# A change to a kernel

A Trainium2 kernel in raw Bass. Each change is traced through the code before it is run; then its result is given, and at the end why.

## The inputs

The reference program's inputs, by name, type and shape:

~~~text
x: float32 [8, 256, 256]
ctx_1024: float32 [8, 256, 256]
mask_1x1xSxS2_ik0: int32 [1, 1, 256, 256]
L0_xattn_Wq: float32 [256, 256]
L0_xattn_bq: float32 [256]
L0_xattn_Wk: float32 [256, 256]
L0_xattn_bk: float32 [256]
L0_xattn_Wv: float32 [256, 256]
L0_xattn_bv: float32 [256]
L0_xattn_Wo: float32 [256, 256]
L0_xattn_bo: float32 [256]
L0_ffn_gate_w: float32 [256, 8]
L0_ffn_w1: float32 [8, 256, 512]
L0_ffn_b1: float32 [8, 512]
L0_ffn_ln1_g: float32 [8, 512]
L0_ffn_ln1_b: float32 [8, 512]
L0_ffn_w2: float32 [8, 512, 256]
L0_ffn_b2: float32 [8, 256]
L0_ffn_ln_g: float32 [256]
L0_ffn_ln_b: float32 [256]
L1_xattn_Wq: float32 [256, 256]
L1_xattn_Wk: float32 [256, 256]
L1_xattn_Wv: float32 [256, 256]
L1_xattn_Wu: float32 [256, 256]
L1_xattn_bu: float32 [256]
L1_ffn_wg: float32 [32, 256]
L1_ffn_w1: float32 [32, 256, 256]
L1_ffn_w2: float32 [32, 256, 256]
L1_ffn_w3: float32 [32, 256, 256]
L1_ffn_sw1: float32 [256, 256]
L1_ffn_sw2: float32 [256, 256]
L1_ffn_sw3: float32 [256, 256]
~~~

## The kernel

This version passes the check below. Parts that the changes do not touch are left out, as marked.

~~~python
import numpy as np
import concourse.bass as bass
from concourse import mybir
from contextlib import ExitStack
fp32 = mybir.dt.float32
fp32r = mybir.dt.float32r
bf16 = mybir.dt.bfloat16
int32 = mybir.dt.int32
ALU = mybir.AluOpType
ACT = mybir.ActivationFunctionType
AX = mybir.AxisListType
P = 128
B, S, D = 8, 256, 256
N = B * S
NT = N // P
TB = S // P
KT = D // P
H, DH = 16, 16
HV = 32
# ... lines 20 to 26 stand in the diff
CHOOSE = 10
TILES0 = N * K0 // P + E0 - 1 + 1
E1, K1, H1 = 32, 4, 256
G1, LG1 = 8, 4
GE1 = E1 // G1
HT1 = H1 // P
CAP = int(1.25 * N * K1 / E1)
SLOTS1 = E1 * CAP
SLOT_TILES = [(s, min(P, CAP - s)) for s in range(0, CAP, P)]
class Program:
    def __init__(self, nc, dram):
        self.nc = nc
        self.dram = dram
        self.sems = {}
        self.stack = ExitStack()
        self.lasting = ExitStack()
        self.top = 16640
        self.limit = 229344
    def sem(self, name):
        if name not in self.sems:
            self.sems[name] = self.stack.enter_context(self.nc.semaphore(name))
        return self.sems[name]
    def pool_dma_sem(self, name):
        return self.lasting.enter_context(self.nc.semaphore(name))
    def renew_semaphores(self):
        sems = list(self.sems.values())
        def clear(engine, n):
            for sem in sems[n::5]:
                engine.sem_clear(sem)
        with self.nc.Block() as block:
            @block.sync
            def _(sp):
                clear(sp, 0)
            @block.tensor
            def _(pe):
                clear(pe, 1)
            @block.scalar
            def _(act):
                clear(act, 2)
            @block.vector
            def _(dve):
                clear(dve, 3)
            @block.gpsimd
            def _(pool):
                clear(pool, 4)
        self.stack.close()
        self.sems = {}
    def sb(self, name, shape, dtype):
        size = int(np.prod(shape[1:])) * (2 if dtype == bf16 else 4)
        at = self.top
        self.top = (at + size + 31) // 32 * 32
        assert self.top <= self.limit, (name, self.top)
        return self.nc.alloc_sbuf_tensor_at(name, shape, dtype, offset=at)
    def scratch(self, name, shape, dtype):
        return self.nc.dram_tensor(name, shape, dtype, kind="Internal").ap()
def across_partitions(ap, n):
    return bass.AP(ap.tensor, ap.offset, [[0, P], [1, n]])
def load_constants(p):
    nc, d = p.nc, p.dram
    c = {}
    c["x"] = p.sb("x_res", [P, NT, D], fp32)
    for l in (0, 1):
        for w in ("q", "k", "v", "o"):
            c[f"w{w}{l}"] = p.sb(f"w{w}{l}", [P, KT, D], fp32)
    for n in ("bq0", "bk0"):
        c[n] = p.sb(n, [P, KT], fp32)
    for n in ("bv0", "bo0", "bo1"):
        c[n] = p.sb(n, [P, D], fp32)
    c["ident"] = p.sb("ident", [P, P], fp32)
    c["identb"] = p.sb("identb", [P, P], bf16)
    c["mask_qk"] = p.sb("mask_qk", [P, TB, S], bf16)
    c["mask_kq"] = p.sb("mask_kq", [P, TB, S], bf16)
    c["minus_half"] = p.sb("minus_half", [P, NT], fp32)
    c["zero_row"] = p.sb("zero_row", [P, D], fp32)
    c["stats"] = p.sb("x_stats", [P, NT, 6], fp32)
    c["kv_loaded"], c["x_loaded"], made = p.sem("kv_weights_loaded"), p.sem("x_loaded"), p.sem("constants_made")
    ident_zero = p.sem("identity_zeroed")
    with nc.Block() as block:
        @block.sync
        def _(sp):
# ... lines 107 to 125 left out
class KeysAndValues:
# ... lines 127 to 149 left out
    def begin_dve(self, dve):
        for u in (0, 1):
            self.nc.vector.memset(self.vv[u][:, :, :, DH:DH + 1], 1.0).then_inc(self.ones, 1)
            self.nc.vector.memset(self.vv[u][:, :, :, DH + 1:HV], 0.0).then_inc(self.ones, 1)
# ... lines 154 to 193 left out
    def low(self, dve, b, u):
# ... lines 195 to 206 left out
        for t in range(TB):
            heads = self.ps_v[u][:, t].rearrange("p (h e) -> p h e", h=H)
            if self.l == 0:
                ins = nc.vector.tensor_tensor(self.vv[u][:, t, :, 0:DH], heads,
                                              c["bv0"][:].rearrange("p (h e) -> p h e", h=H), ALU.add)
            else:
                ins = nc.vector.tensor_copy(self.vv[u][:, t, :, 0:DH], heads)
# ... lines 214 to 313 left out
def first_projections(p, c):
# ... lines 315 to 321 left out
    with nc.Block() as block:
# ... lines 323 to 351 left out
        def _(dve):
            kv.begin_dve(dve)
            q.begin_dve(dve)
            dve.wait_ge(c["x_loaded"], 16)
            for t in range(NT):
                nc.vector.bn_stats(c["stats"][:, t], c["x"][:, t]).then_inc(x_stats, 1)
            dve.wait_ge(x_stats, NT)
            q.aggregate(dve, range(NT))
            dve.wait_ge(q_loaded, 32)
            nc.vector.tensor_scalar(c["wq0"][:], c["wq0"][:], DH ** -0.5, None, ALU.mult).then_inc(scaled, 1)
            nc.vector.tensor_scalar(c["bq0"][:], c["bq0"][:], DH ** -0.5, None, ALU.mult).then_inc(scaled, 1)
            dve.wait_ge(scaled, 2)
            dve.wait_ge(q.rstd_done, 1)
            in_steps(dve, B, [(0, on(dve, q.norm)), (0, on(dve, kv.low)), (2, on(dve, q.low))])
            dve.wait_ge(rest_loaded, 16 * 9)
            for n, m in enumerate(("mask_qk", "mask_kq")):
                nc.vector.tensor_scalar(c[m][:], raw[:, n], 0, NEG, ALU.is_equal, ALU.mult).then_inc(scaled, 1)
            nc.vector.tensor_scalar(c["wq1"][:], c["wq1"][:], D ** -0.5, None, ALU.mult).then_inc(scaled, 1)
            dve.wait_ge(scaled, 5)
    q.psum.close()
    kv.psum.close()
def attention(p, c, l, R, fill):
    nc = p.nc
    masked = l == 0
    start = p.top
    KS = [p.sb(f"k_stack{l}{u}", [STACK, H, S], fp32r) for u in (0, 1)]
    QS = [p.sb(f"q_stack{l}{u}", [STACK, H, S], fp32r) for u in (0, 1)]
    V = [p.sb(f"v{l}{u}", [P, TB, H, HV], fp32) for u in (0, 1)]
    NMAX = [p.sb(f"neg_max{l}{u}", [P, TB, H], fp32) for u in (0, 1)]
    MT = p.sb(f"neg_max_t{l}", [H, 2, S], fp32r)
    NP = 4
    PT = p.sb(f"probs{l}", [P, NP, TB, S], fp32)
    VT = p.sb(f"mixed_t{l}", [P, 2, S], fp32)
    RINV = p.sb(f"rinv{l}", [P, TB, H], fp32)
    O = p.sb(f"attn{l}", [P, TB, D], fp32)
    OT = p.sb(f"attn_t{l}", [P, KT, S], fp32)
    p.top = start
    psum = ExitStack()
    ps_s = [psum.enter_context(nc.psum_tensor(f"ps_s{l}{u}", [P, 2, S], fp32)) for u in (0, 1)]
    ps_p = [psum.enter_context(nc.psum_tensor(f"ps_p{l}{u}", [P, TB, S], fp32)) for u in (0, 1)]
    ps_v = psum.enter_context(nc.psum_tensor(f"ps_vt{l}", [P, 512], fp32))
    ps_o = psum.enter_context(nc.psum_tensor(f"ps_o{l}", [P, TB, 512], fp32))
    ps_m = psum.enter_context(nc.psum_tensor(f"ps_m{l}", [P, 512], fp32))
    ps_y = ps_o[:, 0].rearrange("p (t d) -> p t d", t=TB)
    md = p.scratch(f"md{l}", [B, 2, H, S], fp32)
    X = c["x"]
    first_set, stacks_set = p.sem(f"first_stacks_set{l}"), p.sem(f"stacks_set{l}")
    loaded = [[p.sem(f"kqv_loaded{l}{u}{part}") for part in (0, 1)] for u in (0, 1)]
    scored = p.sem(f"scored{l}")
    reduced = p.sem(f"max_reduced{l}")
    max_turned = p.sem(f"max_turned{l}")
    max_split = p.sem(f"max_split{l}")
    max_stored, max_loaded = p.sem(f"max_stored{l}"), p.sem(f"max_loaded{l}")
    shifted = p.sem(f"scores_shifted{l}")
    probs_done = p.sem(f"probs_done{l}")
    mixed = p.sem(f"values_mixed{l}")
    o_scaled, o_turned, ot_copied = p.sem(f"o_scaled{l}"), p.sem(f"o_turned{l}"), p.sem(f"ot_copied{l}")
    vt_copied, vt_turned = p.sem(f"vt_copied{l}"), p.sem(f"vt_turned{l}")
    y_done, x_added, bias_added = p.sem(f"y_done{l}"), p.sem(f"x_added{l}"), p.sem(f"bias_added{l}")
    LOADS = 7 * 16
    HH = H // 2
    G = H // HQ
    UNITS = (1, 1, 2, 1, 2, 1, 2, 2, 2, 2, 0, 0, 0, 0, 0, 0)
    assert sum(UNITS) == H and sum(UNITS[:6]) == HH
    TURN_MAXIMA = 10
    TURN_MIXED = {10: 0, 12: 1, 14: 2}
    TURN_LAST, NORMALISE, TURN_O, COPY_O, PROJECT, ADD = 1, 2, 5, 6, 7, 8
    R_TURN, R_COPY, R_LOGITS, R_EXP, R_NORM, R_COUNT, R_PLACE = 0, 1, 2, 4, 12, 14, 14
    R_CHOOSE = {6: (0,), 7: (1, 2), 8: (3, 4), 9: (5, 6), 10: (7, 8), 11: (9,)}
    def units(h):
        return range(sum(UNITS[:h]), sum(UNITS[:h + 1]))
    def exists(b, ahead):
        return not isinstance(b, int) or 0 <= b + ahead < B
    def each_batch(engine, f):
        f(0, 0)
        f(1, 1)
        with engine.Fori(0, B // 2 - 2) as i:
            f(i * 2 + 2, 0)
            f(i * 2 + 3, 1)
        f(B - 2, 0)
        f(B - 1, 1)
    with nc.Block() as block:
# ... lines 434 to 445 stand in the diff
                    R.keep_turned(pool, b - 2)
                if exists(b, 0):
                    for t in range(TB):
                        at = X[:, bass.ds(b * TB + t, 1), :].rearrange("p o d -> p (o d)")
                        nc.gpsimd.tensor_tensor(at, at, c[f"bo{l}"][:], ALU.add).then_inc(bias_added, 1)
                if exists(b, -1):
                    R.invert(pool, b - 1)
                    if l == 0:
                        R.keep_xn(pool, b - 1, 1 - u)
                if exists(b, -2) and l == 1:
                    R.scatter(pool, b - 2, u)
            each_batch(pool, batch)
            batch(B, 0)
            if l == 1:
                R.keep_turned(pool, B - 1)
                pool.wait_ge(R.xt_kept, B + 1)
            else:
                pool.wait_ge(R.xn_kept, B + 2)
        @block.sync
        def _(sp):
            def load(b, u, part):
                sp.wait_ge(mixed, b * H + (part + 1) * HH)
                heads = slice(part * HH, (part + 1) * HH)
                for name, buf, parts in (("kd", KS[u], (0, 1, 0)), ("qd", QS[u], (0, 0, 1))):
                    for row, hl in enumerate(parts):
                        src = c[f"{name}{l}"][hl, :, bass.ds(b * S, S)].rearrange("(h e) t -> e h t", h=H)
                        sp.dma_start(buf[row * DH:(row + 1) * DH, heads].bitcast(fp32), src[:, heads])\
                            .then_inc(loaded[u][part], 16)
                sp.dma_start(V[u][:, :, heads],
                             c[f"vd{l}"][bass.ds(b * S, S), :].rearrange("(t p) (h e) -> p t h e", p=P, h=H)[:, :, heads])\
                    .then_inc(loaded[u][part], 16)
            def maxima(b, u):
                sp.wait_ge(max_split, b * 2 + 2)
                sp.dma_start(md[bass.ds(b, 1)].rearrange("o a h t -> h (o a) t"), MT[:].bitcast(fp32)).then_inc(max_stored, 16)
                sp.wait_ge(max_stored, b * 16 + 16)
# ... lines 481 to 490 stand in the diff
                if exists(b, 1):
                    load(b + 1, 1 - u, 1)
                if exists(b, 2):
                    load(b + 2, u, 0)
                if exists(b, 1):
                    maxima(b + 1, 1 - u)
                if fill:
                    fill(sp, b)
            each_batch(sp, batch)
            if fill:
                sp.wait_ge(c["filled"], B * c["FILLS"] * 16)
        @block.tensor
        def _(pe):
            pe.sem_inc(mixed, 2 * H)
            pe.sem_inc(vt_turned, 2)
            def score(b, u, n):
                if n % HH == 0:
                    pe.wait_ge(loaded[u][n // HH], (use_of(b, u) + 1) * LOADS)
                pe.wait_ge(reduced, b * H + n + 1)
# ... lines 510 to 516 stand in the diff
                last.then_inc(scored, 1)
            def turn_maxima(b, u):
                pe.wait_ge(reduced, b * H + H + 2)
                for qt in range(TB):
                    last = nc.tensor.transpose(ps_m[0:H, qt * P:(qt + 1) * P], NMAX[u][:, qt], c["ident"][:])
                last.then_inc(max_turned, 1)
            def shift(b, u, h):
                pe.wait_ge(probs_done, b * H + h + 1)
                for kt in range(TB):
                    last = nc.tensor.matmul(ps_p[h % 2][:, kt], KS[u][:, h, kt * P:(kt + 1) * P], QS[u][:, h],
                                            start=True, stop=not masked)
                    if masked:
                        last = nc.tensor.matmul(ps_p[h % 2][:, kt], c["identb"][:], c["mask_kq"][:, kt],
                                                start=False, stop=True)
                last.then_inc(shifted, 1)
            def mix(b, u, h):
                pe.wait_ge(probs_done, b * H + h + 3)
                if h % HQ == 0:
                    pe.wait_ge(vt_copied, b * G + h // HQ + 1)
                rows = ps_v[h % HQ * HV:(h % HQ + 1) * HV, 0:S]
                for kt in range(TB):
                    last = nc.tensor.matmul(rows, V[u][:, kt, h], PT[:, h % NP, kt], start=kt == 0, stop=kt == TB - 1)
                last.then_inc(mixed, 1)
            def turn_mixed(b, g):
                pe.wait_ge(vt_copied, b * G + g + 2)
                if g == 0:
                    pe.wait_ge(o_scaled, b + 1)
                    pe.wait_ge(x_added, b + 1)
                for qt in range(TB):
                    last = nc.tensor.transpose(ps_o[:, qt, g * P:(g + 1) * P], VT[:, g % 2, qt * P:(qt + 1) * P], c["ident"][:])
                last.then_inc(vt_turned, 1)
            def turn_o(b):
                pe.wait_ge(o_scaled, b + 2)
                if isinstance(b, int) and b == 0:
                    pe.wait_ge(max_split, b * 2 + 4)
                for k in range(KT):
                    for t in range(TB):
                        last = nc.tensor.transpose(ps_m[:, k * S + t * P:k * S + (t + 1) * P], O[:, t, k * P:(k + 1) * P],
                                                   c["ident"][:])
                last.then_inc(o_turned, 1)
            def project(b):
                pe.wait_ge(ot_copied, b + 1)
                for t in range(TB):
                    for k in range(KT):
                        last = nc.tensor.matmul(ps_y[:, t], OT[:, k, t * P:(t + 1) * P], c[f"wo{l}"][:, k],
                                                start=k == 0, stop=k == KT - 1)
                last.then_inc(y_done, 1)
            R.begin_pe(pe)
# ... lines 565 to 571 stand in the diff
                    shift(b, u, h)
                    if exists(b, 1):
                        for n in units(h):
                            score(b + 1, 1 - u, n)
                    if h >= 1:
                        mix(b, u, h - 1)
                    elif exists(b, -1):
                        mix(b - 1, 1 - u, H - 1)
                    if exists(b, 1) and h == TURN_MAXIMA:
                        turn_maxima(b + 1, 1 - u)
                    if exists(b, -2):
                        if h == R_TURN:
                            R.turn(pe, b - 2, u, ps_m)
                        if h == R_LOGITS:
                            R.logits(pe, b - 2, ps_m)
                        if h == R_COUNT:
                            if exists(b, 1):
                                pe.wait_ge(max_split, b * 2 + 4)
                            R.count(pe, b - 2, ps_m)
                    if exists(b, -1):
                        if h == TURN_LAST:
                            turn_mixed(b - 1, G - 1)
                        if h == TURN_O:
                            if exists(b, -2):
                                pe.wait_ge(R.exp_done, b * TB)
                            turn_o(b - 1)
                        if h == PROJECT:
                            project(b - 1)
                    if h in TURN_MIXED:
                        turn_mixed(b, TURN_MIXED[h])
            each_batch(pe, batch)
            mix(B - 1, (B - 1) % 2, H - 1)
            turn_mixed(B - 1, G - 1)
            R.turn(pe, B - 2, 0, ps_m)
            R.logits(pe, B - 2, ps_m)
            pe.wait_ge(R.exp_done, B * TB)
            turn_o(B - 1)
            project(B - 1)
            R.count(pe, B - 2, ps_m)
            R.turn(pe, B - 1, 1, ps_m)
            R.logits(pe, B - 1, ps_m)
            pe.wait_ge(R.exp_done, (B + 1) * TB)
            R.count(pe, B - 1, ps_m)
        @block.vector
        def _(dve):
            dve.sem_inc(reduced, 2)
            dve.sem_inc(o_scaled, 1)
            dve.sem_inc(x_added, 1)
            def reduce(b, u, n):
                dve.wait_ge(scored, b * H + n + 1)
                hp = 2 * (n // 2)
                nc.vector.tensor_reduce(NMAX[u][:, n % 2, hp:hp + 2], ps_s[n % 2][:], AX.X, ALU.max,
                                        negate=True).then_inc(reduced, 1)
            def split_maxima(b):
                dve.wait_ge(max_turned, b + 1)
                if exists(b, -1):
                    dve.wait_ge(max_stored, b * 16)
                rows = ps_m[0:H, 0:S]
                nc.vector.tensor_copy(MT[:, 0], rows).then_inc(max_split, 1)
                dve.wait_ge(max_split, b * 2 + 1)
                nc.vector.tensor_tensor(MT[:, 1], rows, MT[:, 0].bitcast(fp32), ALU.subtract).then_inc(max_split, 1)
            sums = ps_o[:].rearrange("p t (h e) -> p t h e", h=H)
            def invert(b):
                dve.wait_ge(vt_turned, (b + 1) * G + 2)
                nc.vector.reciprocal(RINV[:], sums[:, :, :, DH]).then_inc(rinv_done, 1)
            def normalise(b, t):
                dve.wait_ge(rinv_done, b + 1)
                ins = nc.vector.tensor_tensor(O[:, t].rearrange("p (h e) -> p h e", h=H), sums[:, t, :, 0:DH],
                                              RINV[:, t].unsqueeze(2).broadcast_to([P, H, DH]), ALU.mult)
                if t == TB - 1:
                    ins.then_inc(o_scaled, 1)
            def add(b):
                dve.wait_ge(bias_added, b * TB + TB)
                dve.wait_ge(y_done, b + 1)
                at = X[:, bass.ds(b * TB, TB), :]
                nc.vector.tensor_tensor(at, ps_y[:], at, ALU.add).then_inc(x_added, 1)
            def stats(b, t):
                dve.wait_ge(x_added, b + 2)
                R.stats(dve, b, t)
            rinv_done = p.sem(f"rinv_done{l}")
            R.begin_dve(dve)
            nc.vector.memset(KS[0][32:64].bitcast(fp32), 0.0).then_inc(first_set, 1)
# ... lines 654 to 743 left out
    last = n // unroll
# ... lines 745 to 759 left out
    c["before"] = p.sb("before", [P, P], bf16)
# ... lines 761 to 786 left out
class Routing:
# ... lines 788 to 895 left out
    def turn(self, pe, r, u, bank):
        pe.wait_ge(self.xn_done, r + 2)
        pe.wait_ge(self.places_read, r + 1)
        for t in range(TB):
            for k in range(KT):
                last = self.nc.tensor.transpose(bank[:, k * S + t * P:k * S + (t + 1) * P], self.xn[u][:, t, k * P:(k + 1) * P],
                                                self.c["ident"][:])
        last.then_inc(self.xt_turned, 1)
    def copy_turned(self, act, r, bank):
# ... lines 905 to 908 left out
        self.nc.scalar.activation(self.xnt[:].rearrange("p k t -> p (k t)"), bank[:], ACT.Copy).then_inc(self.xt_copied, 1)
# ... lines 910 to 912 left out
    def logits(self, pe, r, bank):
        pe.wait_ge(self.xt_copied, r + 1)
        for t in range(TB):
            for k in range(KT):
                last = self.nc.tensor.matmul(bank[:, t * self.E:(t + 1) * self.E], self.xnt[:, k, t * P:(t + 1) * P],
                                             self.gate[:, k], start=k == 0, stop=k == KT - 1)
        last.then_inc(self.logits_done, 1)
    def top(self, dve, r, bank):
        dve.wait_ge(self.logits_done, r + 2)
        dve.wait_ge(self.exp_done, r * TB + TB)
        self.nc.vector.tensor_reduce(self.ntop[:], bank[:, 0:TB * self.E].rearrange("p (t e) -> p t e", t=TB), AX.X, ALU.max,
                                     negate=True).then_inc(self.top_done, 1)
    def exp(self, act, r, bank):
        act.wait_ge(self.top_done, r + 1)
        act.wait_ge(self.step, (r + 1) * self.STEPS)
        for t in range(TB):
            self.nc.scalar.activation(self.ex[:, t], bank[:, t * self.E:(t + 1) * self.E], ACT.Exp,
# ... lines 930 to 1021 left out
    def count(self, pe, r, bank):
        nc, E = self.nc, self.E
        pe.wait_ge(self.chosen, r + 1)
        nc.tensor.matmul(bank[:, 0:TB * E], self.c["before"][:], self.M[:].rearrange("p t e -> p (t e)"), start=True, stop=False)
        for t in range(TB - 1):
            nc.tensor.matmul(bank[:, (t + 1) * E:TB * E].rearrange("p (t e) -> p t e", e=E), self.c["ones"][:],
                             self.M[:, t:t + 1].broadcast_to([P, TB - 1 - t, E]), start=False, stop=t == TB - 2)
        for t in range(TB):
            last = nc.tensor.matmul(bank[:, TB * E:(TB + 1) * E], self.c["ones"][:], self.M[:, t], start=t == 0, stop=t == TB - 1)
        last.then_inc(self.counted, 1)
    def place(self, dve, r, u, bank):
# ... lines 1033 to 1037 left out
        then(nc.vector.tensor_tensor(self.where[:], bank[:, 0:TB * E].rearrange("p (t e) -> p t e", t=TB),
                                     self.carry[:].unsqueeze(1).broadcast_to([P, TB, E]), ALU.add))
        ready()
        nc.vector.tensor_tensor(self.carry[:], self.carry[:], bank[:, TB * E:(TB + 1) * E], ALU.add)\
# ... lines 1042 to 1741 left out
~~~

## The check

Each version is built for the chip and then run in the instruction-level simulator with its race detector on. The run must end, and the outputs must be finite and agree with the reference within bounds. A version can fail by a data race, a semaphore race, a deadlock, NaN or inf, wrong values, a read of memory that it has not written, or a refusal by the build. The simulator fills memory that was never written with NaN and refuses most reads of bytes that still belong to an earlier tile.

## Change 1, to the kernel above

~~~diff
--- before.py
+++ after.py
@@ -20,7 +20,8 @@
 HQ = P // HV
 NEG = -float(2 ** 100)
 EPS = 1e-5
-ROW_MAX = 64
+ROW_PAD = 64
+ROW_MAX = ROW_PAD + 1
 STACK = ROW_MAX + 2
 E0, K0, H0 = 8, 2, 512
 HT0 = H0 // P
@@ -434,12 +435,14 @@
         @block.gpsimd
         def _(pool):
             nc.gpsimd.memset(QS[0][32:64].bitcast(fp32), 0.0).then_inc(first_set, 1)
-            nc.gpsimd.memset(KS[0][ROW_MAX:STACK].bitcast(fp32), 1.0).then_inc(stacks_set, 1)
+            nc.gpsimd.memset(QS[0][ROW_PAD:STACK].bitcast(fp32), 0.0).then_inc(first_set, 1)
+            nc.gpsimd.memset(KS[0][ROW_PAD:STACK].bitcast(fp32), 1.0).then_inc(stacks_set, 1)
             nc.gpsimd.memset(QS[1][32:64].bitcast(fp32), 0.0).then_inc(stacks_set, 1)
+            nc.gpsimd.memset(QS[1][ROW_PAD:STACK].bitcast(fp32), 0.0).then_inc(stacks_set, 1)
             nc.gpsimd.memset(KS[1][32:64].bitcast(fp32), 0.0).then_inc(stacks_set, 1)
-            nc.gpsimd.memset(KS[1][ROW_MAX:STACK].bitcast(fp32), 1.0).then_inc(stacks_set, 1)
-            pool.wait_ge(first_set, 2)
-            pool.wait_ge(stacks_set, 4)
+            nc.gpsimd.memset(KS[1][ROW_PAD:STACK].bitcast(fp32), 1.0).then_inc(stacks_set, 1)
+            pool.wait_ge(first_set, 3)
+            pool.wait_ge(stacks_set, 5)
             R.begin_pool(pool)
             def batch(b, u):
                 if exists(b, -2) and l == 1:
@@ -481,10 +484,10 @@
                 sp.dma_start(QS[u][ROW_MAX:STACK].rearrange("a h t -> a (h t)").bitcast(fp32),
                              md[bass.ds(b, 1)].rearrange("o a h t -> (o a) (h t)")).then_inc(max_loaded, 16)
             sp.dma_start(R.gate[:], p.dram[f"m{l}_gate_w"]).then_inc(R.gate_loaded, 16)
-            sp.wait_ge(first_set, 2)
+            sp.wait_ge(first_set, 3)
             load(0, 0, 0)
             load(0, 0, 1)
-            sp.wait_ge(stacks_set, 4)
+            sp.wait_ge(stacks_set, 5)
             load(1, 1, 0)
             maxima(0, 0)
             def batch(b, u):
@@ -510,7 +513,7 @@
                 bank, qt = ps_s[n % 2], n % 2
                 for j in (0, 1):
                     h = 2 * (n // 2) + j
-                    last = nc.tensor.matmul(bank[:, j], QS[u][0:3 * DH, h, qt * P:(qt + 1) * P], KS[u][0:3 * DH, h],
+                    last = nc.tensor.matmul(bank[:, j], QS[u][0:ROW_PAD + 1, h, qt * P:(qt + 1) * P], KS[u][0:ROW_PAD + 1, h],
                                             start=True, stop=not masked)
                     if masked:
                         last = nc.tensor.matmul(bank[:, j], c["identb"][:], c["mask_qk"][:, qt], start=False, stop=True)
@@ -565,7 +568,7 @@
             for n in range(H):
                 score(0, 0, n)
             turn_maxima(0, 0)
-            pe.wait_ge(stacks_set, 4)
+            pe.wait_ge(stacks_set, 5)
             def batch(b, u):
                 pe.wait_ge(max_loaded, b * 16 + 16)
                 for h in range(H):
~~~

### Trace

1. The hunks, in order.
 - Constants: `ROW_PAD = 64`, `ROW_MAX` goes from 64 to 65, and `STACK = ROW_MAX + 2` goes from 66 to 67. The shapes of `KS` and `QS` become `[67, H, S]`.
 - Pool setup: there are two new zero memsets, `QS[0][64:67]` (first_set) and `QS[1][64:67]` (stacks_set). The ones memsets of `KS` go from rows 64:66 to rows 64:67. The Pool waits become 3 and 5.
 - SP: waits on `first_set` 3 and `stacks_set` 5. The maxima DMA now lands in `QS[u][65:67]`.
 - `score`: the contraction rows go from 0:48 to 0:65 for `QS[u]` and `KS[u]`, output to `ps_s`.
 - PE: the wait before the first `batch` becomes `stacks_set` 5.

2. Shapes and space. `sb` sizes a tile from `shape[1:]`, so 66 to 67 partitions changes no byte count: `H * S * 4` = 16384 bytes per partition, as before. 67 is within 128. The growth is zero, so no sum is needed.

3. Are the new compute operands legal in their partitions? The Pool memsets start at partition 64, as the old ones did, and cover 3 partitions. `QS[...][65:67]`, which starts at an odd partition, is touched as its own operand only by the DMA. The maxima were loaded there by DMA before too, at 64. The score operands start at partition 0 with 65 rows, and `shift` takes the full `KS[u][:, h, ...]` with 67 rows. Both start at partition 0, and both operands of each matmul carry the same row count. The Pool writes SBUF only. This closes.

4. The maxima DMA shape. The destination `QS[u][ROW_MAX:STACK]` is rows 65 and 66, and the source `md[b]` rearranged to `(o a) (h t)` is 2 rows of 4096. These match, 2 by 4096.

5. The arithmetic of the rows. Rows 0:48 hold the three parts. Rows 48:64 stay zero in both stacks, since memset 32:64 comes first and the load rewrites only 32:48. Row 64 is 0.0 in `QS` and 1.0 in `KS`, so it adds 0. Rows 65 and 66 are the max halves in `QS` against 1.0 in `KS`. `score` sums rows 0:65 and gets the same product plus 0. `shift` sums all 67 and gets the same product plus both maxima halves. If every row is set in time, the values are right.

6. Counts on `first_set`. Increments: Pool `QS[0][32:64]`, Pool `QS[0][64:67]`, DVE `nc.vector.memset(KS[0][32:64]...)`. That is 3, matching `pool.wait_ge(first_set, 3)` and `sp.wait_ge(first_set, 3)`.

7. Counts on `stacks_set`. Increments: `KS[0][64:67]`, `QS[1][32:64]`, `QS[1][64:67]`, `KS[1][32:64]`, `KS[1][64:67]`. That is 5, matching the three waits for 5. Each wait asks for the full total, so no subset can meet it. No deadlock follows from these counts.

8. Who writes the bytes `score` newly reads, before the first read? The new rows are 48:65. For `QS[0]`, rows 48:64 come from the Pool memset of 32:64 and row 64 from the new memset; both are on `first_set`. For `KS[0]`, rows 48:64 come from the DVE memset, also on `first_set`. Row 64 of `KS[0]` comes from `memset(KS[0][ROW_PAD:STACK]..., 1.0).then_inc(stacks_set, 1)`, which is on the other semaphore.

9. What does PE wait on before `score(0, 0, 0)`? In order: `pe.wait_ge(loaded[0][0], (use + 1) * LOADS)` with LOADS 112, then `pe.wait_ge(reduced, 1)`. The `loaded[0][0]` increments come from SP DMAs issued after `sp.wait_ge(first_set, 3)`. The chain therefore covers the three memsets of step 6 and the loads. It does not cover the third Pool instruction, which writes `KS[0][64:67]`.

10. Could `reduced` supply the order? `dve.sem_inc(reduced, 2)` meets it for n = 0 and n = 1, and it is the first printed DVE instruction. It is not ordered behind any Pool memset. For n = 2 the wait of 3 is met by `reduce(0, 0, 0)`, which waits on `scored` from PE itself, and that gives no Pool edge either.

11. Could part 1 of the load supply it? Score n = 8 waits for `loaded[0][1]` at 112. `load(0, 0, 1)` is issued by SP before `sp.wait_ge(stacks_set, 5)`. Again only `first_set` stands behind it. All 16 scores of batch 0 run before `pe.wait_ge(stacks_set, 5)`, because that line comes after the `for n in range(H): score(0, 0, n)` loop and `turn_maxima(0, 0)`. `R.begin_pe(pe)` is not printed, so nothing printed there orders the memset.

12. Could the Pool queue order save it? The memset that writes `KS[0][64]` stands after both `first_set` memsets of Pool, so an increment of `first_set` says nothing about the later instruction. It would have to be ahead of the increment, not behind. Core k of GPSIMD also runs its share on its own, and partitions 64:67 belong to core 4. The Trainium skill's "GPSIMD Engine Reference" says completion gates only what waits on the instruction's own semaphore.

13. Did the passing kernel have this pair? It read `KS[u][0:3 * DH]`, rows 0:48, in `score`, and the ones rows started at 64. Only `shift` read them, and `shift` follows PE's `stacks_set` wait. The overlap at partition 64 is new: PE reads `KS[0][64, h, :]` while Pool may write `KS[0][64:67]`.

14. How close in time? The memset covers 4096 elements per partition, several microseconds at 1.2 GHz, and starts about when SP is released. The seven loads of part 0 take at least about 2 µs. Whether the bytes are set first depends on the schedule; the missing order does not.

15. The other buffer. `score(1, 1, n)` runs inside `batch(0, 0)`, after `pe.wait_ge(stacks_set, 5)`, so `QS[1][64]` and `KS[1][64]` are set. SP's `load(1, 1, 0)` also follows the 5. This closes.

16. Middle trips. For b = 10, `score(11, 1, n)` reads `QS[1][0:65]` while `maxima(11, 1)` writes rows 65 and 66. The partitions are disjoint, so no conflict arises. Row 64 is written only by the setup memsets. For b = B - 1 = 7, `exists(b, 1)` is false and no score is issued. With B = 8, b = 10 does not occur; b = 4 with `score(5, 1, n)` gives the same disjoint rows.

17. Maxima DMA against the new memsets. `QS[0][64:67]` is zeroed under `first_set` 3, and `QS[1][64:67]` under `stacks_set` 5. SP waits for both before `maxima(0, 0)`. This closes.

18. Ranking. The only fault found is `KS[0]` row 64: a Pool write on `stacks_set` and a PE read in `score(0, 0, n)` guarded only by `first_set`. It exists on every schedule as a missing order, already in layer 0. A read before the write is merely possible on an early schedule. The forecast is a data race in SBUF.

Verdict before the run: it fails with a data race (chance of passing: 5 in 100).

### Result

The version failed with a data race.

~~~text
RaceCondition: Single-core race (core 0)
READ(k_stack00_783) without proper synchronization with prior op WRITE(k_stack00_783) which is Pool instruction #19, but this READ is only synchronized with Pool instructions through #18.
Prior Instruction I-802 :  PL Memset out=[dt.float32@k_stack00_783_set+262144:[[4096, 3], [1, 4096]]] mode=Const constant=1065353216  update:S[stacks_set0]++1
Current Instruction I-1219 :  PE Matmult wait:S[max_reduced0]>=1 out=[dt.float32@ps_s00_set:[[512, 128], [1, 256]]] in=[dt.float32r@k_stack00_783_set:[[4096, 65], [1, 256]], dt.float32r@q_stack00_785_set:[[4096, 65], [1, 128]]] start_tensor_calc=True stop_tensor_calc=False tile_size=(128, 128) tile_position=(0, 0) 
~~~

## Trying a fix

Step 9 found this fault: I-802, Pool instruction #19, sets `KS[0][ROW_PAD:STACK]` and raises `stacks_set`, but I-1219, the first `score` matmul, is synchronized only through #18. PE must wait for `stacks_set` 5 before the score loop; moving its existing wait there leaves every count unchanged.

~~~diff
--- before.py
+++ after.py
@@ -566,8 +566,8 @@
                 last.then_inc(y_done, 1)
             R.begin_pe(pe)
+            pe.wait_ge(stacks_set, 5)
             for n in range(H):
                 score(0, 0, n)
             turn_maxima(0, 0)
-            pe.wait_ge(stacks_set, 5)
             def batch(b, u):
                 pe.wait_ge(max_loaded, b * 16 + 16)
~~~

With all five `stacks_set` increments required first, every `score(0, 0, n)` follows the write of `KS[0]` row 64; its other setup rows still stand behind `first_set` through the loads. The five Pool memsets wait for nothing on PE, so the earlier wait brings no cycle. Later `shift` calls still follow it in PE order. Counts and space stay unchanged. The remaining risk is a fault that the race hid, such as one in the 65-row contraction. Chance of passing: 93 in 100.

The patched version passed the check.

The pass confirms that the missing order was the fault in the simulator; the patched version was not run on a chip. The patch cures it with more order than needed. "PE must wait for `stacks_set` 5" overstates it: batch 0's scores need only the `KS[0]` memset. The wait gives up their possible overlap with the four second-buffer memsets. The change is kept whole, and no other printed place needs mending.

## Why change 1 failed

The rule, from the code and message: a wait orders a reader behind the instructions whose increments it needs, behind the compute instructions ahead of those in the same queue where the increment is a compute instruction's, and behind what those had waited for, not behind a later instruction of the same queue. Before the change, `score` read rows 0:48, and `shift` followed PE's `stacks_set` wait.

The missing order is real on a chip too. Its effect is unclear: only inf or NaN left in `KS[0]` row 64 would harm, as its partner in `QS[0]` is an ordered 0.0.

The trace in hindsight. Steps 8 to 11 decided it, and the message bears out their finding for the first score.

Step 12 is false in "partitions 64:67 belong to core 4": counted from the operand's start partition, the three rows belong to core 0. The finding does not rest on it.

The counts 3 and 5, the 112 of `LOADS` and the 16384 bytes recompute correctly. Step 16 began with a trip that does not exist and replaced it with b = 4.

Step 11 left `R.begin_pe` unseen; the message settles that nothing there orders the write. Step 14 was a timing estimate that no run tests, and it never weighed the zero in row 64 of `QS[0]`. The pass of the patched version supports the closures of steps 15 and 17.

To carry over. When a matmul's contraction is widened over rows that another engine sets up, find the semaphore that each setup write increments and check that the first widened read stands behind a wait that needs that increment, or one on a later compute instruction or a drain of the writing engine, on its own engine or through a chain of waits on others. A wait placed for the old, later reader does not cover it.
